# A change to a kernel

A Trainium2 kernel in raw Bass. Each change is traced through the code before it is run; then its result is given, and at the end why.

## The inputs

From the reference program:

~~~python
kernel_name = 'mk_gnn_ffn_d2_gnn_r16_1f936d'
~~~

The reference program's inputs, by name, type and shape:

~~~text
x: float32 [625, 512]
src: int32 [20000]
dst: int32 [20000]
L0_gnn_W_conv: float32 [512, 128]
L0_gnn_b_conv: float32 [128]
L0_gnn_W_lin: float32 [128, 512]
L0_gnn_b_lin: float32 [512]
L0_ffn_Wa: float32 [3, 160, 160]
L0_ffn_ba: float32 [3, 160]
L0_ffn_Ws: float32 [3, 160, 160]
L0_ffn_bs: float32 [3, 160]
L1_gnn_W: float32 [3, 512, 512]
L1_gnn_b: float32 [3, 512]
L1_ffn_Wr: float32 [15, 512]
L1_ffn_br: float32 [15]
L1_ffn_W1: float32 [16, 512, 2048]
L1_ffn_b1: float32 [16, 2048]
L1_ffn_W2: float32 [16, 2048, 512]
L1_ffn_b2: float32 [16, 512]
~~~

## The kernel

This version passes the check below. Parts that the changes do not touch are left out, as marked.

~~~python
from contextlib import ExitStack
import numpy as np
import concourse.bass as bass
from concourse import mybir
F32 = mybir.dt.float32
BF16 = mybir.dt.bfloat16
F16 = mybir.dt.float16
I32 = mybir.dt.int32
U32 = mybir.dt.uint32
ALU = mybir.AluOpType
ACT = mybir.ActivationFunctionType
AX = mybir.AxisListType
N_NODES, DIM, N_EDGES = 625, 512, 20000
NCH = 5
NC = N_NODES // NCH
KD = DIM // 128
HALF = (N_NODES + 1) // 2
NPAD = 2 * HALF
HALVES = ((0, HALF), (HALF, N_NODES))
EPS = 1e-5
RING = 4
GROUP = RING * NC
EG = N_EDGES // GROUP
# ... lines 24 to 28 left out
GM, GT = 128, GE - 128
CASES = 4
# ... lines 31 to 33 left out
NE, HID = 16, 2048
MH = HID // 128
SA, SB_ = 64, 32
ROWS = SA + SB_
FIXED = 2
MORE = (N_NODES - 1) // SA
# ... lines 40 to 46 stand in the diff
        ctx.enter_context(nc.allow_non_contiguous_dma(reason="small bias columns"))
        def sb(name, shape, dt=F32):
            return ctx.enter_context(nc.sbuf_tensor(name, shape, dt))
        def sem(name):
            return ctx.enter_context(nc.semaphore(name))
        w1_sb = [sb(f"w1_{b}", [128, KD, HID]) for b in range(2)]
        w2_sb = [sb(f"w2_{b}", [128, MH, DIM]) for b in range(2)]
        xs = sb("xs", [128, NCH, DIM])
        xn = sb("xn", [128, NCH, DIM])
        XT = sb("XT", [128, 4 * NPAD])
        H = sb("H", [128, NCH * DIM])
        FB = sb("FB", [128, 4 * NPAD])
        C = sb("C", [128, NCH, NPAD])
        G = sb("G", [128, KD * DIM])
        ident = sb("ident", [128, 128])
# ... lines 62 to 67 left out
        iota = sb("iota", [128, NPAD], F16)
# ... lines 69 to 81 left out
        small = sb("small", [128, 760])
        ranges = sb("ranges", [1, 3, NCH], I32)
        npairs_t = sb("npairs_t", [1, 1], I32)
        home = small[:, 728:744]
        thr = small[:, 640:656]
# ... lines 87 to 92 stand in the diff
        assert RING * (SW + DW) // 2 <= 1512
        loops = G[:, 0:NCH * NC].bitcast(BF16)
        ident16 = loops[0:NC, GROUP:GROUP + NC]
        wconv = H[:, 1880:1880 + DIM].rearrange("p (k n) -> p k n", k=KD)
# ... lines 97 to 122 left out
        fold = FB[:, DIM:DIM + 16]
        lgT = FB[:, 640:640 + N_NODES]
        wr_nat = XT[0:15, 1280:1280 + DIM]
        h_sb = H[:, 0:3 * DIM].rearrange("p (t n) -> p t n", t=3)
        xT = [H[:, 1536 + b * KD * SA:1536 + (b + 1) * KD * SA].rearrange("p (k s) -> p k s", k=KD) for b in range(2)]
# ... lines 128 to 145 stand in the diff
            names = " ".join(f"d{i}" for i in range(len(dims)))
            if len(dims) > 1:
                v = v.rearrange(f"p ({names}) -> p {names}", **{f"d{i}": d for i, d in enumerate(dims)})
            return v
        leaf = sv(150, NCH, NE)
        keys = sv(716, NCH)
        oh16 = small[:, 230:230 + NCH * NE // 2].bitcast(BF16).rearrange("p (c e) -> p c e", e=NE)
        s_edges, s_x, s_wconv, s_blin, s_cols = (sem(n) for n in ("edges_in", "x_in", "wconv_in", "blin_in", "cols_in"))
        s_wlin, s_ffnw, s_win, s_gw, s_bg2 = (sem(n) for n in ("wlin_in", "ffnw_in", "win_in", "gnnw_in", "bg2_in"))
        s_w1 = [sem(f"w1_in{b}") for b in range(2)]
        s_w2 = [[sem(f"w2_in{b}_{q}") for q in range(4)] for b in range(2)]
        s_iota, s_ident, s_rev, s_ones, s_loops, s_winz = (sem(n) for n in
            ("iota_ready", "ident_ready", "rev_ready", "ones_ready", "loops_ready", "win_cleared"))
        s_pool = sem("pool_chain")
        s_wz = sem("ffn_weights_cleared")
        s_dve = sem("dve_chain")
        s_var, s_std, s_ln = sem("var_ready"), sem("std_ready"), sem("layernorm_ready")
        s_tp, s_tpc = sem("transposed"), sem("transposed_copied")
        s_h0, s_h0c = sem("h0_ready"), sem("h0_copied")
        s_onehot, s_used = sem("onehot_ready"), sem("onehot_used")
        s_er, s_mm, s_ecol, s_mmrow, s_range = (sem(n) for n in ("edge_floats", "group_min_max", "edge_columns", "min_max_rows", "ranges_ready"))
        s_near, s_dhot, s_go = sem("square_distances"), sem("target_onehot_ready"), sem("group_start")
        s_blk, s_h0s = sem("block_counted"), sem("h0_scaled")
        s_sq, s_disc, s_ct, s_turned, s_A = (sem(n) for n in
            ("sqrt_degree_ready", "inverse_ready", "block_scaled", "block_turned", "adjacency_ready"))
        s_agg0, s_agg0c, s_lin, s_x1 = sem("agg0_ready"), sem("agg0_copied"), sem("lin_ready"), sem("x1_ready")
# ... lines 172 to 178 stand in the diff
        s_lg, s_oh, s_rank, s_table = (sem(n) for n in ("logits", "onehot16", "ranks", "table_ready"))
# ... lines 180 to 193 stand in the diff
        def rows16(n):
            return ((0, n // 16 * 16), (n // 16 * 16, n))
        n_ffnw = [0]
        @block.sync
        def _(sp):
            for i, e in enumerate((src, dst)):
                sp.dma_start(ei[:, i, :], e.rearrange("(g e) -> g e", e=GROUP)).then_inc(s_edges, 16)
            xv = x.rearrange("(c p) d -> p c d", p=NC)
            for a, b in rows16(NC):
                sp.dma_start(xs[a:b, :, :], xv[a:b]).then_inc(s_x, 16)
            sp.dma_start(wconv, Wconv.rearrange("(k p) n -> p k n", p=128)).then_inc(s_wconv, 16)
            sp.wait_ge(s_wz, 1)
            sp.dma_start(bconv_c[:, :], bconv.rearrange("(p a) -> p a", a=1)).then_inc(s_cols, 16)
            for l in range(2):
                sp.dma_start(bg_c[:, l, :], bg[l, :].rearrange("(k p) -> p k", p=128)).then_inc(s_cols, 16)
            sp.dma_start(br_b[0:NC, :], br.rearrange("(a n) -> a n", a=1).to_broadcast([NC, 15])).then_inc(s_cols, 16)
# ... lines 210 to 228 left out
            sp.wait_ge(s_winz, 1)
            for q, (w, b) in enumerate(((Wa, ba), (Ws, bs))):
                for s in range(2):
                    for f0, i0 in ((0, 0), (2, 35)):
                        for f in range(2):
                            r = 2 * (f0 + f) + s
                            sp.dma_start(win[r:r + 1, 2 * q + s, :], w[0, :, i0 + f:i0 + f + 1].rearrange("o a -> a o")).then_inc(s_win, 16)
                    sp.dma_start(win[8 + s:9 + s, 2 * q + s, :], b[0:1, :]).then_inc(s_win, 16)
            for b in range(2):
                for k in range(KD):
                    sp.dma_start(w1_sb[b][:, k, :], W1[b, k * 128:(k + 1) * 128, :]).then_inc(s_w1[b], 16)
                for q in range(4):
                    sp.dma_start(w2_sb[b][:, 4 * q:4 * q + 4, :],
                                 W2[b, q * DIM:(q + 1) * DIM, :].rearrange("(p m) n -> p m n", p=128)).then_inc(s_w2[b][q], 16)
            sp.wait_ge(s_blk, NCH)
            sp.dma_start(blin_b[0:NC, :], blin.rearrange("(a n) -> a n", a=1).to_broadcast([NC, DIM])).then_inc(s_blin, 16)
            sp.wait_ge(s_h0, 2)
            sp.dma_start(wlin, Wlin).then_inc(s_wlin, 16)
            sp.wait_ge(s_y3, 3)
            for l in range(3):
                if l:
                    sp.wait_ge(s_gh, NCH * l)
                sp.dma_start(Gw, Wg[l].rearrange("(k p) n -> p k n", p=128)).then_inc(s_gw, 16)
                if l == 0:
# ... lines 253 to 259 stand in the diff
                for b in range(2):
                    done = 2 * p + b + 1
                    e = sp.value_load(tab[0:1, bass.ds(done + 1, 1)], min_val=0, max_val=NE - 1)
                    for k in range(KD):
                        if k < KD - 1:
                            sp.wait_ge(s_w1u, (done - 1) * (KD - 1) + k + 1)
                        else:
                            sp.wait_ge(s_h, done * 2)
                        sp.dma_start(w1_sb[b][:, k, :], W1[bass.ds(e, 1), k * 128:(k + 1) * 128, :].rearrange("a p n -> (a p) n")).then_inc(s_w1[b], 16)
                    for q in range(4):
# ... lines 270 to 280 stand in the diff
            def link(ins):
                n[0] += 1
                ins.then_inc(s_pool, 1)
                pool.wait_ge(s_pool, n[0])
            nc.gpsimd.iota(iota_i[:, :], pattern=[[1, NPAD]], base=0, channel_multiplier=0).then_inc(s_iota, 1)
            nc.gpsimd.iota(part_i, pattern=[[0, 1]], base=0, channel_multiplier=1)
            nc.gpsimd.iota(rev_i, pattern=[[0, NCH * 4], [-1, 16]], base=16, channel_multiplier=0).then_inc(s_rev, 1)
# ... lines 288 to 297 left out
            nc.gpsimd.memset(S[:, :, NPAD:SW], 1.0).then_inc(s_ones, 1)
            link(nc.gpsimd.memset(loops[:, :], 0.0))
            nc.gpsimd.affine_select(out=ident16, in_=ident16, compare_op=ALU.not_equal, fill=1.0, base=0,
                                    pattern=[[-1, NC]], channel_multiplier=1).then_inc(s_loops, 1)
            nc.gpsimd.memset(G[:, 1024:1024 + 4 * GE], 0.0).then_inc(s_winz, 1)
            pool.wait_ge(s_blk, NCH)
# ... lines 304 to 309 stand in the diff
            def sqrt_var(batches=ALL_CHUNKS):
                for first, end in batches:
                    batch_no[0] += 1
                    act.wait_ge(s_var, batch_no[0])
                    nc.scalar.activation(rstd[0:NC, first:end], rstd[0:NC, first:end], ACT.Sqrt).then_inc(s_std, 1)
            tp_no = [0]
            def copy_chunk(c, bank):
                tp_no[0] += 1
                act.wait_ge(s_tp, tp_no[0])
                nc.scalar.activation(XTn[:, :, c * NC:(c + 1) * NC], P[:, bank, 0:KD * NC].rearrange("p (k n) -> p k n", k=KD),
                                     ACT.Copy).then_inc(s_tpc, 1)
# ... lines 321 to 326 left out
            def target_onehots(t):
# ... lines 328 to 331 left out
                with act.Fori(0, length) as u:
                    act.wait_ge(s_dhot, (base + u) * ACT_D + ACT_D)
                    act.sem_inc(s_go, 1)
# ... lines 335 to 402 left out
            nc.scalar.activation(lgT[:, 0:4 * NC], P[:, 7, 0:4 * NC], ACT.Copy).then_inc(s_lgc, 1)
            copy_chunk(4, 6)
            nc.scalar.activation(rstd[0:1, 0:1], ones[0:1, 0:1], ACT.Gelu)
            act.sem_inc(s_ycp, 1)
            act.wait_ge(s_table, 1)
            last = act.value_load(npairs_t[0:1, 0:1], min_val=NE // 2 - 1, max_val=MAX_PAIRS - 1)
            def tile_out(p, b, end=False):
                i = 2 * p + b
                more = end and b == 0
                act.wait_ge(s_bTc, i + 1)
# ... lines 413 to 419 left out
                if more:
                    act.wait_ge(s_hTB, 1)
                    for m in range(MH):
                        c = 4 * (m % 4) + m // 4
# ... lines 424 to 435 stand in the diff
            for b in range(2):
                tile_out(last, b, end=True)
        @block.tensor
        def _(pe):
# ... lines 440 to 444 left out
            for i in range(2):
                for j in range(RING):
                    at = (i * RING + j) * EG
# ... lines 448 to 450 left out
            for i in range(2):
                mm = nc.tensor.matmul(P[0:1, 7, i * EG:(i + 1) * EG], stats[0:EG, 0, i:i + 1], ident[0:EG, 0:EG], start=True, stop=True)
            mm.then_inc(s_mmrow, 1)
# ... lines 454 to 488 left out
            def conv_chunk(c, bank, at):
                pe.wait_ge(s_tpc, c + 1)
                for k in range(KD):
                    mm = nc.tensor.matmul(P[0:NC, bank, at:at + 128], XTn[:, k, c * NC:(c + 1) * NC],
# ... lines 493 to 498 left out
            for k in range(5):
                bank, at = (6, k * 128) if k < 4 else (7, 128)
# ... lines 501 to 529 left out
            for c in range(NCH):
                for i, (a, b) in enumerate(HALVES):
                    mm = nc.tensor.matmul(P[:, 2 + i, 0:b - a], h0[0:NC, c, :], C[0:NC, c, a:b], start=(c == 0), stop=(c == NCH - 1))
# ... lines 533 to 548 left out
            for g in range(4 * NT):
# ... lines 550 to 557 left out
                if layer == 0:
                    w = win[:, t, 0:GM] if t < CASES else win_tail.rearrange("p c n -> p (c n)")
                    mm = nc.tensor.matmul(bank, w, fT[:, a:b], start=True, stop=True)
                elif t < CASES:
                    tail = slice(t * GT, (t + 1) * GT)
                    nc.tensor.matmul(bank, wmid[:, t // 2, :], ffn_features(0, t)[:, a:b], start=True, stop=False)
                    mm = nc.tensor.matmul(bank, wmid[tail, 2, :], ffn_features(0, CASES)[tail, a:b], start=False, stop=True)
                else:
                    nc.tensor.matmul(bank, wmid[:, 4, :], ffn_features(0, CASES)[:, a:b], start=True, stop=False, skip_group_check=True)
                    for c in range(CASES):
                        mm = nc.tensor.matmul(P[c * GT:(c + 1) * GT, g % 8, 0:b - a], wmid[:, 3, c * GT:(c + 1) * GT],
                                              ffn_features(0, c)[:, a:b], start=False, stop=True, skip_group_check=True)
                mm.then_inc(s_fm, 1)
            for h, (a, b) in enumerate(HALVES):
# ... lines 572 to 574 left out
                for t in range(NT):
                    mm = nc.tensor.matmul(P[0:2 * CASES, 4 + h, 0:b - a], w3_T[:, t, :], ffn_features(1, t)[:, a:b],
# ... lines 577 to 586 left out
            def gnn_h(l, first=False):
                pe.wait_ge(s_gw, 16 * (l + 1))
                for c in range(NCH):
                    if first:
                        pe.wait_ge(s_tpc, NCH + c + 1)
                    for k in range(KD):
                        if not first and c == 0 and k in (0, KD - 1):
                            pe.wait_ge(s_gac, l * (2 * KD) - (2 if k == 0 else 0))
                        mm = nc.tensor.matmul(P[0:NC, c, :], XTn[:, k, c * NC:(c + 1) * NC], Gw[:, k, :], start=(k == 0), stop=(k == KD - 1))
                    mm.then_inc(s_gh, 1)
            gnn_h(0, first=True)
            with pe.Fori(0, 2) as l:
                for g in range(2 * KD):
                    m, (a, b) = g // 2, HALVES[g % 2]
                    for c in range(NCH):
                        if g == 0:
                            pe.wait_ge(s_ghc, l * NCH + c + 1)
                        mm = nc.tensor.matmul(P[:, (5 + g) % 8, 0:b - a], Hn[0:NC, c, m * 128:(m + 1) * 128], C[0:NC, c, a:b],
# ... lines 605 to 607 left out
            for t in range(NCH):
                for c in range(NCH):
                    if t == 0:
                        pe.wait_ge(s_ghc, 2 * NCH + c + 1)
                    mm = nc.tensor.matmul(P[0:NC, (5 + t) % 8, :], C[0:NC, c, t * NC:(t + 1) * NC], Hn[0:NC, c, :],
                                          start=(c == 0), stop=(c == NCH - 1))
                mm.then_inc(s_ga, 1)
            def logits(bank, a, b):
                for k in range(KD):
                    mm = nc.tensor.matmul(P[32 * k:32 * (k + 1), bank, 0:b - a], wr_T[:, k, :], XTn[:, k, a:b], start=True, stop=True)
# ... lines 618 to 620 left out
            for c in range(4):
                pe.wait_ge(s_ln, 3 * NCH + c + 1)
# ... lines 623 to 625 left out
            pe.wait_ge(s_ln, 4 * NCH)
# ... lines 627 to 639 left out
            for j in range(NCH):
                mm = nc.tensor.matmul(P[:, 6, (j + 1) * NE:(NCH + 1) * NE], ones16[0:NC, :],
                                      oh16[0:NC, j:j + 1, :].to_broadcast([NC, NCH - j, NE]), start=False, stop=(j == NCH - 1), skip_group_check=True)
            mm.then_inc(s_rank, 1)
            pe.wait_ge(s_b1, 16)
# ... lines 645 to 684 stand in the diff
                w1b = w1_sb[b][:, :, :].rearrange("p k (q n) -> p k q n", q=4)
                def first_a(h, k):
                    for g in range(2):
                        mm = nc.tensor.matmul(P[g * SA:(g + 1) * SA, h, :], xT[b][:, k, :], w1a[:, k, h, g],
                                              start=(k == 0), stop=(k == KD - 1))
                    if k == KD - 1:
                        mm.then_inc(s_h, 1)
                    elif h == 1:
                        mm.then_inc(s_w1u, 1)
                def first_b(k):
                    for g in range(4):
                        mm = nc.tensor.matmul(P[g * SB_:(g + 1) * SB_, 2, :], xTB[:, k, :], w1b[:, k, g],
                                              start=(k == 0), stop=(k == KD - 1))
                    if k == KD - 1:
                        mm.then_inc(s_hB, 1)
                def turn(to, h):
                    for j in range(4):
                        t = nc.tensor.transpose(P[:, to, j * 128:(j + 1) * 128], h_sb[:, h, j * 128:(j + 1) * 128], ident[:, :])
                    return t
                for k in range(KD):
# ... lines 705 to 711 stand in the diff
                        first_b(k)
# ... lines 713 to 732 stand in the diff
                            mm = nc.tensor.matmul(P[g * SA:(g + 1) * SA, 7, 0:256], hT[:, m, :], w2_sb[b][:, m, g * 256:(g + 1) * 256],
# ... lines 734 to 763 stand in the diff
                    mm.then_inc(s_l2B, 1)
# ... lines 765 to 785 stand in the diff
            def link(ins):
                n[0] += 1
                ins.then_inc(s_dve, 1)
                dve.wait_ge(s_dve, n[0])
            tt, ts, stt = nc.vector.tensor_tensor, nc.vector.tensor_scalar, nc.vector.scalar_tensor_tensor
            dve.wait_ge(s_edges, 32)
            link(nc.vector.tensor_copy(er, ei))
            dve.sem_inc(s_er, 1)
            nc.vector.tensor_reduce(stats[0:EG, 0, 0:1], er[:, 1, :], AX.X, ALU.min)
            nc.vector.tensor_reduce(stats[0:EG, 0, 1:2], er[:, 1, :], AX.X, ALU.max).then_inc(s_mm, 1)
# ... lines 796 to 804 left out
            first = iota[0:1, 0:NCH * NC].rearrange("p (t n) -> p t n", n=NC)[:, :, 0:1].to_broadcast([1, NCH, EG])
# ... lines 806 to 821 left out
            link(ts(cnt, cnt, 1.0, None, ALU.max))
            dve.wait_ge(s_ones, 3)
            link(nc.vector.tensor_tensor_scan(cum5, ones[0:1, 0:NCH], cnt, 0.0, ALU.mult, ALU.add))
            nc.vector.tensor_copy(ranges[0:1, 0, :], lo)
# ... lines 826 to 835 stand in the diff
                lo_g = dve.value_load(ranges[0:1, 0, t:t + 1], min_val=0, max_val=EG - 1)
                length = dve.value_load(ranges[0:1, 1, t:t + 1], min_val=1, max_val=EG)
                base = dve.value_load(ranges[0:1, 2, t:t + 1], min_val=0, max_val=NCH * EG)
                even = t * NC - t % 2
                with dve.Fori(0, length) as u:
# ... lines 841 to 850 left out
            def norm(chunk_ready=None, batches=ALL_CHUNKS):
                for first, end in batches:
                    for c in range(first, end):
                        if chunk_ready:
                            chunk_ready(c)
                        last = nc.vector.bn_stats(stats[0:NC, c, :], xs[0:NC, c, :])
                    link(last)
                    for c in range(first, end):
                        last = nc.vector.bn_aggr(mv[0:NC, c, :], stats[0:NC, c, :])
# ... lines 860 to 881 left out
            for c in range(NCH):
                last = tt(xs[0:NC, c, :], xs[0:NC, c, :], blin_b[0:NC, :], ALU.add)
# ... lines 884 to 919 left out
            ts(y3T[:, 0:HALF], P[0:2 * CASES, 4, 0:HALF], b3_c[:, 0:1], None, ALU.add).then_inc(s_y3c, 1)
# ... lines 921 to 935 left out
            tt(xs[0:NC, :, 128:160], xs[0:NC, :, 128:160], oh[0:NC].rearrange("p (c s) n -> p c (s n)", s=2), ALU.add)
            link(tt(xs[0:NC, :, 160:161], xs[0:NC, :, 160:161], car[0:NC, :].unsqueeze(2), ALU.add))
            norm()
            with dve.Fori(0, 3) as l:
                for c in range(NCH):
# ... lines 941 to 946 stand in the diff
                link(tt(xn[0:NC, c, :], P[0:NC, (5 + c) % 8, :], bg2_b[0:NC, :], ALU.add))
                stt(xs[0:NC, c, :], xn[0:NC, c, :], 0.0, xs[0:NC, c, :], ALU.max, ALU.add).then_inc(s_x3, 1)
                dve.wait_ge(s_x3, c + 1)
            norm(x3_chunk, LAST_CHUNKS)
            dve.wait_ge(s_lgT, 2)
            nc.vector.tensor_copy(lgT[:, 4 * NC:N_NODES], P[:, 0, 0:NC]).then_inc(s_lgc, 1)
# ... lines 953 to 959 left out
            for d in range(4):
# ... lines 961 to 963 left out
                if d == 0:
                    nc.vector.tensor_copy(right[:, :, :, 1], here)
                    link(ts(right[:, :, :, 0], here, -1.0, 1.0, ALU.mult, ALU.add))
                else:
# ... lines 968 to 973 stand in the diff
            cmpo = sv(518, TAB + 2 - NE, NE)
            more, last2, tmp = small[:, 744:750], small[:, 750:751], small[:, 752:756]
            ts(thr[:, :], iota[:, 0:16], float(SA), None, ALU.mult)
            dve.wait_ge(s_rank, 1)
# ... lines 978 to 998 left out
            tt(sel[0:NC], iota[0:NC, 0:SA].unsqueeze(1).to_broadcast([NC, NCH, SA]),
               le[0:NC, :].unsqueeze(2).to_broadcast([NC, NCH, SA]), ALU.is_equal).then_inc(s_sel, 1)
# ... lines 1001 to 1005 left out
            nc.vector.tensor_copy(eid[:, 0:NE], iota[:, 0:NE])
            link(nc.vector.tensor_reduce(tmp[:, 0:1], top[:, :], AX.X, ALU.add))
            link(tt(cmpo[:], cnt16[:, :].unsqueeze(1).to_broadcast([128, TAB + 2 - NE, NE]),
                    iota[:, 0:TAB + 2 - NE].unsqueeze(2).to_broadcast([128, TAB + 2 - NE, NE]), ALU.is_le))
# ... lines 1010 to 1016 stand in the diff
            link(nc.vector.tensor_reduce(tmp[:, 1:2], row, AX.X, ALU.add))
            link(tt(one, one, at2, ALU.subtract))
            tt(tmp[:, 2:3], tmp[:, 1:2], tmp[:, 0:1], ALU.subtract)
            link(tt(tmp[:, 3:4], last2, tmp[:, 0:1], ALU.subtract))
            link(stt(pos, one, tmp[:, 3:4], iota[:, 0:TAB + 2], ALU.mult, ALU.add))
            link(stt(eidf, one, tmp[:, 2:3], eid, ALU.mult, ALU.add))
            nc.vector.tensor_copy(tab[0:1, :], eidf[0:1, :]).then_inc(s_table, 1)
            link(ts(row, pos, float(NE), float(SB_), ALU.min, ALU.mult))
# ... lines 1025 to 1053 stand in the diff
                for t in range(2):
# ... lines 1055 to 1092 stand in the diff
def kernel(**inputs):
    import numpy as _np
    import concourse.bacc as _bacc
    from concourse import mybir as _mybir
# ... lines 1097 to 1107 left out
~~~

## The check

Each version is built for the chip and then run in the instruction-level simulator with its race detector on. The run must end, and the outputs must be finite and agree with the reference within bounds. A version can fail by a data race, a semaphore race, a deadlock, NaN or inf, wrong values, a read of memory that it has not written, or a refusal by the build. The simulator fills memory that was never written with NaN and refuses most reads of bytes that still belong to an earlier tile.

## Change 1, to the kernel above

~~~diff
--- before.py
+++ after.py
@@ -40,7 +40,7 @@
 MAX_PAIRS = NE // 2 + -(-MORE // 2)
 TAB = 2 * MAX_PAIRS
 ROUND = 12582912.0
-FREE_BANKS = ((0, 1), (2, 5), (3, 4), (6, 7))
+EMPTY = 8192.0
 def build(nc, x, src, dst, Wconv, bconv, Wlin, blin, Wa, ba, Ws, bs, Wg, bg, Wr, br, W1, b1, W2, b2, out):
     ctx = ExitStack()
     with ctx:
@@ -87,6 +87,7 @@
         tab = small[0:1, 684:684 + TAB + 2].bitcast(I32)
         offs = small[:, 518:518 + (TAB + 2) * NCH].rearrange("p (t c) -> p t c", c=NCH)
         P = ctx.enter_context(nc.psum_tensor("P", [128, 8, 512], F32))
+        x_dram = nc.dram_tensor("normed_rows", [N_NODES, DIM], F32, kind="Internal").ap()
         sqd = H[:, 1512:1512 + ACT_D * DW // 2].bitcast(BF16).rearrange("p (r n) -> p r n", r=ACT_D)
         S = H[:, 0:RING * SW // 2].bitcast(BF16).rearrange("p (r n) -> p r n", r=RING)
         D = H[:, RING * SW // 2:RING * (SW + DW) // 2].bitcast(BF16).rearrange("p (r n) -> p r n", r=RING)
@@ -128,18 +129,26 @@
         xTB = H[:, 2048:2048 + KD * SB_].rearrange("p (k s) -> p k s", k=KD)
         hT = FB[:, 0:MH * SA].rearrange("p (m s) -> p m s", m=MH)
         hTB = FB[:, MH * SA:MH * ROWS].rearrange("p (m s) -> p m s", m=MH)
-        y_sb = XT[:, 1024:1280]
-        y_sbB = XT[:, 1280:1280 + DIM]
+        y_sb = [XT[:, 1024 + b * 256:1280 + b * 256] for b in range(2)]
+        y_sbB = XT[:, 384:512]
         sel = XT[:, 1792:1792 + NCH * SA].rearrange("p (c s) -> p c s", c=NCH)
-        selB = XT[:, 0:NCH * SB_].rearrange("p (c s) -> p c s", c=NCH)
+        x_row = XT[:, 0:256]
+        x_rowB = XT[:, 256:384]
+        in_tile = C[:, :, :].rearrange("p c n -> p (c n)")[:, 0:(TAB + 2) * NCH].rearrange("p (t c) -> p t c", c=NCH)
+        tok_tile = C[:, :, :].rearrange("p c n -> p (c n)")[:, 160:160 + (TAB + 2) * NCH].rearrange("p (t c) -> p t c", c=NCH)
+        slots = C[:, :, :].rearrange("p c n -> p (c n)")[:, 320:320 + NCH * SA].rearrange("p (c s) -> p c s", c=NCH)
+        slotsB = C[:, :, :].rearrange("p c n -> p (c n)")[:, 640:640 + NCH * SB_].rearrange("p (c s) -> p c s", c=NCH)
+        rows_f = C[:, :, :].rearrange("p c n -> p (c n)")[:, 800:800 + 2 * (TAB + 2)].rearrange("p (a t) -> p a t", a=2)
+        rows_i = C[:, :, :].rearrange("p c n -> p (c n)")[:, 860:860 + 2 * (TAB + 2)].bitcast(I32).rearrange("p (a t) -> p a t", a=2)
+        row_in, row_inB, row_outB, *row_out = (C[:, :, :].rearrange("p c n -> p (c n)")[:, 920 + i:921 + i].bitcast(I32) for i in range(5))
+        spos = C[:, :, :].rearrange("p c n -> p (c n)")[:, 930:930 + NCH]
         b1_nat = G[0:4 * NE, 0:DIM]
-        b1T = G[:, 512:768]
-        bT = [G[:, 768 + b * MH:768 + (b + 1) * MH] for b in range(2)]
-        b2_sb = G[0:NE, 1024:1024 + DIM]
-        bsel = G[0:NE, 1536:1536 + SA]
-        maps = C[:, :, :].rearrange("p c n -> p (c n)")
-        key_row, slot_of, slot_ofB = (maps[:, i * NPAD:i * NPAD + N_NODES] for i in range(3))
-        part, part64, part32, part_t = (small[:, 756 + i:757 + i] for i in range(4))
+        b1T = G[:, 512:512 + NE * (MH + 1)].rearrange("p (e m) -> p e m", e=NE)
+        b1T_flat = G[:, 512:512 + NE * (MH + 1)]
+        bT = [G[:, 800 + b * (MH + 1):800 + (b + 1) * (MH + 1)] for b in range(2)]
+        b2_rows = G[:, 1024:1024 + DIM]
+        part, half_of, quarter_of, part_t = (small[:, 756 + i:757 + i] for i in range(4))
+        token = small[:, 721:721 + NCH]
         def sv(at, *dims):
             n = int(np.prod(dims))
             v = small[:, at:at + n]
@@ -172,7 +181,7 @@
         s_feat, s_fT, s_fTc, s_wmid, s_wmidc = (sem(n) for n in ("feat_ready", "featT", "featT_copied", "wmid_T", "wmid_copied"))
         s_fm, s_fd, s_fa, s_y3 = sem("ffn_mm"), sem("ffn_dve_copied"), sem("ffn_act_copied"), sem("ffn_out_ready")
         s_fTz = sem("inputs_cleared")
-        s_sel, s_selB = sem("tile_selector_ready"), sem("more_selector_ready")
+        s_sel = sem("tile0_selector_ready")
         s_y3c, s_wint = sem("ffn_out_copied"), sem("win_tail_copied")
         s_xsum = sem("x1_plus_norm")
         s_gh, s_ghc, s_ga, s_gac, s_x3 = (sem(n) for n in ("gnn_h", "gnn_h_copied", "gnn_agg", "gnn_agg_copied", "x3_ready"))
@@ -180,14 +189,17 @@
         s_wrz, s_fold, s_lgT, s_lgc = (sem(n) for n in ("router_cleared", "fold_ready", "logits_by_feature", "logits_copied"))
         s_b2, s_b1, s_b1T, s_b1Tc = (sem(n) for n in
             ("b2_in", "b1_in", "b1_transposed", "b1_copied"))
-        s_krow, s_slot, s_bsel, s_comb, s_add = (sem(n) for n in
-            ("key_rows", "slot_map_ready", "bias_selector_ready", "rows_combined", "rows_added"))
+        s_b2z, s_xst, s_ost, s_slots, s_rows, s_idx = (sem(n) for n in
+            ("b2_cleared", "normed_stored", "x3_stored", "slots_ready", "slot_rows", "row_numbers"))
+        s_xr, s_xrB, s_rowB = sem("tile_rows_in"), sem("more_rows_in"), sem("more_cleared")
+        s_yst, s_ystB = [sem(f"tile_out_stored{b}") for b in range(2)], sem("more_out_stored")
+        s_ycpB, s_rin, s_held, s_yfree = sem("more_out_copied"), sem("row_numbers_picked"), sem("gpsimd_held"), sem("tile_out_free")
+        s_xrow, s_xrowc = sem("tile0_rows"), sem("tile0_rows_copied")
         s_xT, s_xTc = sem("tile_transposed"), sem("tile_copied")
         s_h, s_hc, s_hT, s_gelu, s_l2 = (sem(n) for n in ("hidden_bank", "hidden_copied", "hidden_transposed", "gelu_done", "expert_out"))
         s_bTc, s_ycp, s_w1u = sem("tile_bias_copied"), sem("y_copied"), sem("w1_rows_used")
         s_xTB, s_xTBc, s_hB, s_hBc, s_hTB, s_geluB, s_l2B = (sem(n) for n in ("more_transposed",
             "more_copied", "more_hidden", "more_hidden_copied", "more_hidden_transposed", "more_gelu", "more_out"))
-        s_fin, s_out = sem("final_ready"), sem("out_stored")
         block = ctx.enter_context(nc.Block())
         ALL_CHUNKS = ((0, NCH),)
         LAST_CHUNKS = ((0, 3), (3, 4), (4, 5))
@@ -253,7 +265,15 @@
                     sp.dma_start(bg2_b[0:NC, :], bg[2:3, :].to_broadcast([NC, DIM])).then_inc(s_bg2, 16)
             sp.wait_ge(s_gh, NCH * 3)
             sp.dma_start(b1_nat, b1.rearrange("e (q n) -> (e q) n", q=4)).then_inc(s_b1, 16)
-            sp.dma_start(b2_sb, b2).then_inc(s_b2, 16)
+            sp.wait_ge(s_b2z, 1)
+            sp.dma_start(b2_rows[0:NE, :], b2).then_inc(s_b2, 16)
+            for c in range(NCH):
+                sp.wait_ge(s_x3, c + 1)
+                for a, b in rows16(NC):
+                    sp.dma_start(out[c * NC + a:c * NC + b, :], xs[a:b, c, :]).then_inc(s_ost, 16)
+                sp.wait_ge(s_ln, 3 * NCH + c + 1)
+                for a, b in rows16(NC):
+                    sp.dma_start(x_dram[c * NC + a:c * NC + b, :], xn[a:b, c, :]).then_inc(s_xst, 16)
             sp.wait_ge(s_table, 1)
             last = sp.value_load(npairs_t[0:1, 0:1], min_val=NE // 2 - 1, max_val=MAX_PAIRS - 1)
             with sp.Fori(0, last) as p:
@@ -270,11 +290,6 @@
                         sp.wait_ge(s_l2, 4 * (done - 1) + q + 1)
                         sp.dma_start(w2_sb[b][:, 4 * q:4 * q + 4, :],
                                      W2[bass.ds(e, 1), q * DIM:(q + 1) * DIM, :].rearrange("a (p m) n -> p (a m) n", p=128)).then_inc(s_w2[b][q], 16)
-            for c in range(NCH):
-                sp.wait_ge(s_fin, c + 1)
-                for i, (a, b) in enumerate(rows16(NC)):
-                    sp.dma_start(out[c * NC + a:c * NC + b, :], xs[a:b, c, :]).then_inc(s_out, 16)
-            sp.wait_ge(s_out, 16 * 2 * NCH)
         @block.gpsimd
         def _(pool):
             n = [0]
@@ -304,6 +319,58 @@
             nc.gpsimd.memset(fT, 0.0).then_inc(s_fTz, 1)
             pool.wait_ge(s_fTc, 1)
             nc.gpsimd.tensor_tensor(xs[0:NC, :, :], xs[0:NC, :, :], xn[0:NC, :, :], ALU.add).then_inc(s_xsum, 1)
+            pool.wait_ge(s_gh, NCH * 3)
+            nc.gpsimd.memset(b2_rows, 0.0).then_inc(s_b2z, 1)
+            pool.sem_inc(s_yfree, 2)
+            pool.wait_ge(s_xst, 16 * 2 * NCH)
+            pool.wait_ge(s_table, 1)
+            last = pool.value_load(npairs_t[0:1, 0:1], min_val=NE // 2 - 1, max_val=MAX_PAIRS - 1)
+            pool.wait_ge(s_idx, 2)
+            def hold(sem, value):
+                pool.wait_ge(sem, value)
+                pool.sem_inc(s_held, 1)
+            def pick(to, which, i, count):
+                nc.gpsimd.tensor_copy(to, rows_i[:, which, bass.ds(i, 1)]).then_inc(s_rin, 1)
+                hold(s_rin, count)
+            def gather(i, count):
+                pick(row_in, 0, i, count)
+                nc.gpsimd.indirect_dma_start(out=x_row, out_offset=None, in_=x_dram.rearrange("t (g n) -> (t g) n", g=2),
+                                             in_offset=bass.IndirectOffsetOnAxis(ap=row_in, axis=0),
+                                             bounds_check=2 * N_NODES - 1, oob_is_err=False).then_inc(s_xr, 16)
+            def scatter(i, b, count):
+                pick(row_out[b], 0, i, count)
+                nc.gpsimd.indirect_dma_start(out=out.rearrange("t (g n) -> (t g) n", g=2),
+                                             out_offset=bass.IndirectOffsetOnAxis(ap=row_out[b], axis=0), in_=y_sb[b], in_offset=None,
+                                             bounds_check=2 * N_NODES - 1, oob_is_err=False, compute_op=ALU.add).then_inc(s_yst[b], 16)
+            pool.wait_ge(s_xT, 1)
+            gather(1, 1)
+            pick(row_inB, 1, 2 * last, 2)
+            pool.wait_ge(s_rowB, 1)
+            nc.gpsimd.indirect_dma_start(out=x_rowB, out_offset=None, in_=x_dram.rearrange("t (g n) -> (t g) n", g=4),
+                                         in_offset=bass.IndirectOffsetOnAxis(ap=row_inB, axis=0),
+                                         bounds_check=4 * N_NODES - 1, oob_is_err=False).then_inc(s_xrB, 16)
+            pool.wait_ge(s_ost, 16 * 2 * NCH)
+            with pool.Fori(0, last) as p:
+                for b in range(2):
+                    i = 2 * p + b
+                    hold(s_xT, i + 2)
+                    gather(i + 2, 2 * i + 3)
+                    hold(s_ycp, i + 2)
+                    scatter(i, b, 2 * i + 4)
+                    hold(s_yst[b], 16 * p + 16)
+                    pool.sem_inc(s_yfree, 1)
+            hold(s_ycp, 2 * last + 2)
+            scatter(2 * last, 0, 4 * last + 3)
+            pick(row_outB, 1, 2 * last, 4 * last + 4)
+            pool.wait_ge(s_ycpB, 1)
+            nc.gpsimd.indirect_dma_start(out=out.rearrange("t (g n) -> (t g) n", g=4),
+                                         out_offset=bass.IndirectOffsetOnAxis(ap=row_outB, axis=0), in_=y_sbB, in_offset=None,
+                                         bounds_check=4 * N_NODES - 1, oob_is_err=False, compute_op=ALU.add).then_inc(s_ystB, 16)
+            hold(s_ycp, 2 * last + 3)
+            scatter(2 * last + 1, 1, 4 * last + 5)
+            for b in range(2):
+                hold(s_yst[b], 16 * last + 16)
+            pool.wait_ge(s_ystB, 16)
         @block.scalar
         def _(act):
             batch_no = [0]
@@ -424,12 +491,12 @@
                         g = nc.scalar.activation(hTB[:, m, :], P[:, 0, c * SB_:(c + 1) * SB_], ACT.Gelu, bias=bT[b][:, m:m + 1])
                         if m % 4 == 3:
                             g.then_inc(s_geluB, 1)
+                act.wait_ge(s_yfree, i + 1)
                 act.wait_ge(s_l2, 4 * i + 4)
+                nc.scalar.activation(y_sb[b], P[:, 7, 0:256], ACT.Copy).then_inc(s_ycp, 1)
                 if more:
                     act.wait_ge(s_l2B, 1)
-                    for g in range(4):
-                        nc.scalar.activation(y_sbB[g * SB_:(g + 1) * SB_, g * 128:(g + 1) * 128], P[g * SB_:(g + 1) * SB_, 5, 0:128], ACT.Copy)
-                nc.scalar.activation(y_sb, P[:, 7, 0:256], ACT.Copy).then_inc(s_ycp, 1)
+                    nc.scalar.activation(y_sbB, P[:, 5, 0:128], ACT.Copy).then_inc(s_ycpB, 1)
             with act.Fori(0, last) as p:
                 for b in range(2):
                     tile_out(p, b)
@@ -645,40 +712,33 @@
             for r in range(4):
                 t = nc.tensor.transpose(P[:, 5, r * 4 * NE:(r + 1) * 4 * NE], b1_nat.rearrange("p (n r) -> p r n", r=4)[:, r, :], ident[0:4 * NE, 0:4 * NE])
             t.then_inc(s_b1T, 1)
-            def select(i):
-                pe.wait_ge(s_sel, i + 1)
-                for k in range(KD):
-                    for c in range(NCH):
-                        mm = nc.tensor.matmul(P[:, 6, k * SA:(k + 1) * SA], xn[0:NC, c, k * 128:(k + 1) * 128], sel[0:NC, c, :],
-                                              start=(c == 0), stop=(c == NCH - 1))
-                mm.then_inc(s_xT, 1)
+            def turn_rows(i):
+                for j in range(2):
+                    t = nc.tensor.transpose(P[:, 6, 256 + j * 128:256 + (j + 1) * 128], x_row[:, j * 128:(j + 1) * 128], ident[:, :])
+                t.then_inc(s_xT, 1)
             keep_warm(4, xn[0:NC, 0, :], bank=4)
-            select(0)
+            pe.wait_ge(s_sel, 1)
             for c in range(NCH):
-                mm = nc.tensor.matmul(P[:, 2 + 2 * (c // 4), (c % 4) * NC:(c % 4 + 1) * NC], keys[0:NC, c:c + 1].to_broadcast([NC, 128]),
-                                      ident[0:NC, 0:NC], start=True, stop=True)
-            mm.then_inc(s_krow, 1)
-            pe.wait_ge(s_b2, 16)
+                for g in range(2):
+                    mm = nc.tensor.matmul(P[g * SA:(g + 1) * SA, 6, 0:256], sel[0:NC, c, :], xn[0:NC, c, g * 256:(g + 1) * 256],
+                                          start=(c == 0), stop=(c == NCH - 1))
+            mm.then_inc(s_xrow, 1)
+            pe.wait_ge(s_xrowc, 1)
+            turn_rows(0)
+            pe.wait_ge(s_slots, 1)
+            for which, n, at in ((0, SA, slots), (1, SB_, slotsB)):
+                for c in range(NCH):
+                    for g in range(128 // n):
+                        mm = nc.tensor.matmul(P[g * n:(g + 1) * n, 7, which * 32:which * 32 + TAB + 2], at[0:NC, c, :],
+                                              tok_tile[0:NC, :, c], start=(c == 0), stop=(c == NCH - 1), skip_group_check=True)
+            mm.then_inc(s_rows, 1)
             pe.wait_ge(s_table, 1)
             last = pe.value_load(npairs_t[0:1, 0:1], min_val=NE // 2 - 1, max_val=MAX_PAIRS - 1)
-            def combine(c, banks, more=False):
-                for g in range(2):
-                    mm = nc.tensor.matmul(P[0:NC, banks[g], 0:256], slot_of[g * SA:(g + 1) * SA, c * NC:(c + 1) * NC],
-                                          y_sb[g * SA:(g + 1) * SA, :], start=True, stop=not more, skip_group_check=more)
-                if more:
-                    for g in range(2):
-                        mm = nc.tensor.matmul(P[0:NC, banks[g], 0:256], slot_ofB[:, c * NC:(c + 1) * NC],
-                                              y_sbB[:, g * 256:(g + 1) * 256], start=False, stop=True, skip_group_check=True)
-                mm.then_inc(s_comb, 1)
+            pe.wait_ge(s_b2z, 1)
+            pe.wait_ge(s_b2, 16)
             def tile(p, b, end=False):
                 i = 2 * p + b
                 more = end and b == 0
-                def combine_last(c):
-                    if c == 0:
-                        pe.wait_ge(s_slot, i + 1)
-                        pe.wait_ge(s_ycp, i + 1)
-                    pe.wait_ge(s_add, 5 * i + c + 1)
-                    combine(c, (2, 5), more=end and b == 1)
                 pe.wait_ge(s_xTc, i + 1)
                 pe.wait_ge(s_w1[b], 16 * KD * (p + 1))
                 w1a = w1_sb[b][:, :, :].rearrange("p k (h g n) -> p k h g n", h=2, g=2)
@@ -705,7 +765,6 @@
                     first_a(0, k)
                 if more:
                     pe.wait_ge(s_xTBc, 1)
-                    pe.wait_ge(s_add, 5 * i + 1)
                 for k in range(KD):
                     first_a(1, k)
                     if more:
@@ -713,20 +772,18 @@
                     if k == 0:
                         pe.wait_ge(s_hc, 2 * i + 1)
                         turn(3, 0).then_inc(s_hT, 1)
-                if not more:
-                    combine_last(0)
+                pe.wait_ge(s_bTc, i + 1)
+                pe.wait_ge(s_ycp, i + 1)
+                for g in range(2):
+                    nc.tensor.matmul(P[g * SA:(g + 1) * SA, 7, 0:256], bT[b][:, MH:MH + 1].to_broadcast([128, SA]),
+                                     b2_rows[:, g * 256:(g + 1) * 256], start=True, stop=False)
+                if not (end and b):
+                    pe.wait_ge(s_xr, 16 * i + 16)
+                    turn_rows(i + 1)
                 pe.wait_ge(s_hc, 2 * i + 2)
                 turn(4, 1).then_inc(s_hT, 1)
-                if not (end and b):
-                    select(i + 1)
-                if not more:
-                    combine_last(1)
                 def second_a(q):
                     pe.wait_ge(s_w2[b][q], 16 * (p + 1))
-                    if q == 0:
-                        pe.wait_ge(s_bsel, i + 1)
-                        for g in range(2):
-                            nc.tensor.matmul(P[g * SA:(g + 1) * SA, 7, 0:256], bsel, b2_sb[:, g * 256:(g + 1) * 256], start=True, stop=False)
                     pe.wait_ge(s_gelu, 4 * i + q + 1)
                     for m in range(4 * q, 4 * q + 4):
                         for g in range(2):
@@ -734,30 +791,22 @@
                                                   start=False, stop=(m == MH - 1))
                     mm.then_inc(s_l2, 1)
                 def second_b(q):
+                    pe.wait_ge(s_geluB, q + 1)
                     if q == 0:
                         for g in range(4):
-                            nc.tensor.matmul(P[g * SB_:(g + 1) * SB_, 5, 0:128], bsel[:, 0:SB_], b2_sb[:, g * 128:(g + 1) * 128], start=True, stop=False)
-                    pe.wait_ge(s_geluB, q + 1)
+                            nc.tensor.matmul(P[g * SB_:(g + 1) * SB_, 5, 0:128], bT[b][:, MH:MH + 1].to_broadcast([128, SB_]),
+                                             b2_rows[:, g * 128:(g + 1) * 128], start=True, stop=False)
                     for m in range(4 * q, 4 * q + 4):
                         for g in range(4):
                             mm = nc.tensor.matmul(P[g * SB_:(g + 1) * SB_, 5, 0:128], hTB[:, m, :], w2_sb[b][:, m, g * 128:(g + 1) * 128],
                                                   start=False, stop=(m == MH - 1))
                     return mm
-                pe.wait_ge(s_ycp, i + 1)
                 second_a(0)
                 if more:
                     pe.wait_ge(s_hBc, 1)
                     turn(0, 2).then_inc(s_hTB, 1)
-                    combine_last(0)
                 for q in range(1, 4):
-                    if not more:
-                        combine_last(q + 1)
-                    elif q == 3:
-                        pe.wait_ge(s_add, 5 * i + 6)
                     second_a(q)
-                    if more and q < 3:
-                        combine_last(2 * q - 1)
-                        combine_last(2 * q)
                 if more:
                     for q in range(4):
                         mm = second_b(q)
@@ -765,21 +814,12 @@
             with pe.Fori(0, last) as p:
                 for b in range(2):
                     tile(p, b)
-            pe.wait_ge(s_selB, 1)
-            for k in range(KD):
-                for c in range(NCH):
-                    t = nc.tensor.matmul(P[:, 1, k * SB_:(k + 1) * SB_], xn[0:NC, c, k * 128:(k + 1) * 128], selB[0:NC, c, :],
-                                         start=(c == 0), stop=(c == NCH - 1))
+            pe.wait_ge(s_xrB, 16)
+            pe.wait_ge(s_hc, 4 * last)
+            t = nc.tensor.transpose(P[:, 1, 0:128], x_rowB, ident[:, :])
             t.then_inc(s_xTB, 1)
             for b in range(2):
                 tile(last, b, end=True)
-            pe.wait_ge(s_slot, 2 * last + 3)
-            pe.wait_ge(s_ycp, 2 * last + 3)
-            pe.wait_ge(s_add, 10 * last + 11)
-            for c in range(NCH):
-                if c == 4:
-                    pe.wait_ge(s_fin, 1)
-                combine(c, FREE_BANKS[c % 4])
         @block.vector
         def _(dve):
             n = [0]
@@ -826,10 +866,6 @@
             nc.vector.tensor_copy(ranges[0:1, 1, :], cnt)
             tt(ranges[0:1, 2, :], cum5, cnt, ALU.subtract).then_inc(s_range, 1)
             dve.wait_ge(s_range, 1)
-            link(ts(part_t, part, float(SA), None, ALU.is_ge))
-            link(stt(part64, part_t, -float(SA), part, ALU.mult, ALU.add))
-            link(ts(part_t, part64, float(SB_), None, ALU.is_ge))
-            link(stt(part32, part_t, -float(SB_), part64, ALU.mult, ALU.add))
             dve.sem_inc(s_used, RING)
             dve.sem_inc(s_dhot, ACT_D)
             def onehots(t):
@@ -941,6 +977,13 @@
                     dve.wait_ge(s_gh, l * NCH + c + 1)
                     ts(Hn[0:NC, c, :], P[0:NC, c, :], dis_c[0:NC, c:c + 1], None, ALU.mult).then_inc(s_ghc, 1)
             nc.vector.tensor_reduce(fold, ident[:, :].rearrange("p (k o) -> p o k", k=4)[:, 0:16, :], AX.X, ALU.add).then_inc(s_fold, 1)
+            link(ts(part_t, part, 32.0, None, ALU.is_ge))
+            ts(half_of, part, 64.0, -2.0, ALU.is_ge, ALU.add)
+            link(stt(quarter_of, part, 64.0, part_t, ALU.is_ge, ALU.add))
+            link(stt(quarter_of, part, 96.0, quarter_of, ALU.is_ge, ALU.add))
+            link(ts(quarter_of, quarter_of, -4.0, None, ALU.add))
+            link(ts(token, iota[:, 0:NCH], float(NC), part, ALU.mult, ALU.add))
+            ts(token, token, 1.0, None, ALU.add)
             dve.wait_ge(s_bg2, 16)
             def x3_chunk(c):
                 dve.wait_ge(s_ga, 4 * KD + c + 1)
@@ -968,6 +1011,7 @@
                     link(tt(right[:, :, :, 1], level[d][0:NC], here, ALU.mult))
                     link(tt(right[:, :, :, 0], level[d][0:NC], right[:, :, :, 1], ALU.subtract))
             nc.vector.tensor_copy(oh16[0:NC], leaf[0:NC]).then_inc(s_oh, 1)
+            nc.vector.memset(x_rowB, 0.0).then_inc(s_rowB, 1)
             cnt16, top, big, cap, jump, extra = (sv(230 + 16 * i, NE) for i in (3, 4, 5, 6, 7, 8))
             cmp, val, le = sv(374, NE, MORE), sv(518, NCH, NE), keys
             eid, pos, row, one, cmpq = (small[:, 374 + 28 * i:374 + 28 * (i + 1)] for i in range(5))
@@ -1010,7 +1054,7 @@
             link(nc.vector.tensor_reduce(eid[:, NE:TAB + 2], cmpo[:], AX.X, ALU.add))
             link(ts(eid, eid, float(NE - 1), None, ALU.min))
             at2 = cmpq
-            eidf, slotA, slotB = eid, pos, row
+            eidf = eid
             link(ts(at2, iota[:, 0:TAB + 2], last2, None, ALU.is_equal))
             ts(one, iota[:, 0:TAB + 2], tmp[:, 0:1], None, ALU.is_equal)
             link(tt(row, eid, at2, ALU.mult))
@@ -1025,29 +1069,35 @@
             link(stt(one, pos, float(SA), row, ALU.mult, ALU.add))
             link(tt(offs[0:NC], keys[0:NC, :].unsqueeze(1).to_broadcast([NC, TAB + 2, NCH]),
                     one[0:NC, :].unsqueeze(2).to_broadcast([NC, TAB + 2, NCH]), ALU.subtract))
-            def selector(to, n, i, first):
-                off = small[0:NC, bass.ds(518 + i * NCH, NCH)]
-                return tt(to[0:NC], iota[0:NC, first:first + n].unsqueeze(1).to_broadcast([NC, NCH, n]),
-                          off.unsqueeze(2).to_broadcast([NC, NCH, n]), ALU.is_equal)
             dve.wait_ge(s_b1T, 1)
-            nc.vector.tensor_copy(b1T.rearrange("p (e r) -> p r e", r=4), P[:, 5, 0:256].rearrange("p (r e) -> p r e", r=4)).then_inc(s_b1Tc, 1)
+            nc.vector.tensor_copy(b1T[:, :, 0:MH].rearrange("p e (q r) -> p e q r", r=4),
+                                  P[:, 5, 0:256].rearrange("p (r e q) -> p e q r", r=4, q=4))
+            nc.vector.tensor_copy(b1T[:, :, MH], ident[:, 0:NE]).then_inc(s_b1Tc, 1)
             def copy_inputs(i, b):
                 dve.wait_ge(s_xT, i + 1)
-                nc.vector.tensor_copy(xT[b], P[:, 6, 0:KD * SA].rearrange("p (k s) -> p k s", k=KD)).then_inc(s_xTc, 1)
+                nc.vector.tensor_copy(xT[b].rearrange("p (g j) s -> p j g s", g=2),
+                                      P[:, 6, 256:512].rearrange("p (j g s) -> p j g s", j=2, g=2)).then_inc(s_xTc, 1)
             dve.wait_ge(s_table, 1)
+            dve.wait_ge(s_xrow, 1)
+            nc.vector.tensor_copy(x_row, P[:, 6, 0:256]).then_inc(s_xrowc, 1)
             copy_inputs(0, 0)
-            selector(sel, SA, 1, 0).then_inc(s_sel, 1)
+            link(ts(in_tile[0:NC], offs[0:NC], 0.0, None, ALU.is_ge))
+            link(stt(in_tile[0:NC], offs[0:NC], float(ROWS), in_tile[0:NC], ALU.is_lt, ALU.mult))
+            link(tt(offs[0:NC], offs[0:NC], in_tile[0:NC], ALU.mult))
+            link(nc.vector.tensor_reduce(spos[0:NC, :], offs[0:NC].rearrange("p t c -> p c t"), AX.X, ALU.add))
+            tt(tok_tile[0:NC], in_tile[0:NC], token[0:NC, :].unsqueeze(1).to_broadcast([NC, TAB + 2, NCH]), ALU.mult)
+            tt(slots[0:NC], iota[0:NC, 0:SA].unsqueeze(1).to_broadcast([NC, NCH, SA]),
+               spos[0:NC, :].unsqueeze(2).to_broadcast([NC, NCH, SA]), ALU.is_equal)
+            tt(slotsB[0:NC], iota[0:NC, SA:ROWS].unsqueeze(1).to_broadcast([NC, NCH, SB_]),
+               spos[0:NC, :].unsqueeze(2).to_broadcast([NC, NCH, SB_]), ALU.is_equal).then_inc(s_slots, 1)
+            dve.wait_ge(s_rows, 1)
+            for which, per, of in ((0, 2.0, half_of), (1, 4.0, quarter_of)):
+                v = P[:, 7, which * 32:which * 32 + TAB + 2]
+                link(ts(rows_f[:, which, :], v, 0.5, EMPTY, ALU.is_lt, ALU.mult))
+                link(stt(rows_f[:, which, :], v, per, rows_f[:, which, :], ALU.mult, ALU.add))
+                ts(rows_i[:, which, :], rows_f[:, which, :], of, None, ALU.add).then_inc(s_idx, 1)
             dve.wait_ge(s_b1Tc, 1)
             last = dve.value_load(npairs_t[0:1, 0:1], min_val=NE // 2 - 1, max_val=MAX_PAIRS - 1)
-            dve.wait_ge(s_krow, 1)
-            nc.vector.tensor_copy(key_row[:, 0:4 * NC], P[:, 2, 0:4 * NC])
-            link(nc.vector.tensor_copy(key_row[:, 4 * NC:N_NODES], P[:, 4, 0:NC]))
-            ts(slotA, one, part64, None, ALU.add)
-            ts(slotB, one, part32, float(SA), ALU.add, ALU.add)
-            nc.vector.memset(XT[:, 1024:1280 + DIM], 0.0)
-            link(nc.vector.memset(slot_of, 0.0))
-            dve.sem_inc(s_slot, 1)
-            dve.sem_inc(s_add, 1)
             def tile_copies(p, b, end=False):
                 i = 2 * p + b
                 e = dve.value_load(tab[0:1, bass.ds(i, 1)], min_val=0, max_val=NE - 1)
@@ -1055,38 +1105,19 @@
                     dve.wait_ge(s_h, 2 * i + t + 1)
                     nc.vector.tensor_copy(h_sb[:, t, :].rearrange("p (r n) -> p r n", r=4), P[:, t, :].rearrange("p (n r) -> p r n", r=4)).then_inc(s_hc, 1)
                     if t == 0:
-                        nc.vector.tensor_copy(bT[b], b1T[:, bass.ds(e * MH, MH)]).then_inc(s_bTc, 1)
-                        ts(bsel, part[0:NE, :].to_broadcast([NE, SA]), eidf[0:NE, bass.ds(i, 1)], None, ALU.is_equal).then_inc(s_bsel, 1)
+                        nc.vector.tensor_copy(bT[b], b1T_flat[:, bass.ds(e * (MH + 1), MH + 1)]).then_inc(s_bTc, 1)
                 if end and b == 0:
                     dve.wait_ge(s_hB, 1)
                     nc.vector.tensor_copy(h_sb[:, 2, :].rearrange("p (r n) -> p r n", r=4), P[:, 2, :].rearrange("p (n r) -> p r n", r=4)).then_inc(s_hBc, 1)
                 if not (end and b):
                     copy_inputs(i + 1, 1 - b)
-                    if not (end and b == 0):
-                        selector(sel, SA, i + 2, 0).then_inc(s_sel, 1)
-                for c in range(NCH):
-                    dve.wait_ge(s_comb, 5 * i + c + 1)
-                    for g in range(2):
-                        half = xs[0:NC, c, g * 256:(g + 1) * 256]
-                        add = tt(half, half, P[0:NC, (2, 5)[g], 0:256], ALU.add)
-                    add.then_inc(s_add, 1)
-                if end and b == 0:
-                    ts(slot_ofB, key_row, slotB[:, bass.ds(i, 1)], None, ALU.is_equal)
-                ts(slot_of, key_row, slotA[:, bass.ds(i, 1)], None, ALU.is_equal).then_inc(s_slot, 1)
             with dve.Fori(0, last) as p:
                 for b in range(2):
                     tile_copies(p, b)
-            selector(selB, SB_, 2 * last, SA).then_inc(s_selB, 1)
             dve.wait_ge(s_xTB, 1)
             nc.vector.tensor_copy(xTB, P[:, 1, 0:KD * SB_].rearrange("p (k s) -> p k s", k=KD)).then_inc(s_xTBc, 1)
             for b in range(2):
                 tile_copies(last, b, end=True)
-            for c in range(NCH):
-                dve.wait_ge(s_comb, 10 * last + 11 + c)
-                for g in range(2):
-                    half = xs[0:NC, c, g * 256:(g + 1) * 256]
-                    add = tt(half, half, P[0:NC, FREE_BANKS[c % 4][g], 0:256], ALU.add)
-                add.then_inc(s_fin, 1)
 _INS = ["x", "src", "dst", "L0_gnn_W_conv", "L0_gnn_b_conv", "L0_gnn_W_lin", "L0_gnn_b_lin", "L0_ffn_Wa", "L0_ffn_ba",
         "L0_ffn_Ws", "L0_ffn_bs", "L1_gnn_W", "L1_gnn_b", "L1_ffn_Wr", "L1_ffn_br", "L1_ffn_W1", "L1_ffn_b1",
         "L1_ffn_W2", "L1_ffn_b2"]
~~~

### Trace

1. The hunks in order.
- `EMPTY` replaces `FREE_BANKS`. `x_dram` is a new internal DRAM tensor.
- XT gets `y_sb` (1024:1536, two buffers), `y_sbB` (384:512), `x_row` (0:256) and `x_rowB` (256:384).
- C gets `in_tile`, `tok_tile`, `slots`, `slotsB`, `rows_f`, `rows_i`, five index columns and `spos`.
- G gets `b1T` with 17 columns per expert, `bT` and `b2_rows`. `small` gets `token` 721:726.
- Semaphores are exchanged.
- Sync stores x3 into `out` and normed rows into `x_dram`. GpSimd clears `b2_rows`, gathers rows and scatter-adds results.
- Scalar copies outputs into `y_sb[b]`. TensorE swaps selection and combine matmuls for transposes and a slot table in bank 7. VectorE builds the row numbers.

2. Layout. MORE = 624//64 = 9, MAX_PAIRS = 13, TAB = 26, so tables have 28 entries. In C: 0:140, 160:300, 320:640, 640:800, 800:856, 860:916, 920:925, 930:935, all inside 3130 and disjoint. In G: `b1T` ends at 512+272 = 784, `bT` spans 800:834, `b2_rows` 1024:1536. Disjoint. VectorE writes these regions of C only after `dve.wait_ge(s_ga, 4 * KD + c + 1)` has covered the last aggregation.

3. Is `b2_rows` cleared while Gw is still read? `pool.wait_ge(s_gh, NCH * 3)` follows the last Gw matmul. Sync waits `s_b2z` before loading 16 rows; TensorE waits `s_b2z` and `s_b2`. Partitions 16 to 127 are zero, so the one-hot column `ident[:, 0:NE]` picks exactly b2[e].

4. b1 order: the transpose gives P[p, r*64+e*4+q]; the copy puts it at m = 4q+r, as before. Both VectorE copies into `b1T` finish before `dve.wait_ge(s_b1Tc, 1)`, and the later `b1T_flat` read has stride 17, matching.

5. Row numbers. `token` = 125c+p+1. `half_of` is -2 or -1, so 2v+half_of = 2*node+g. `quarter_of` is -4..-1, so 4v+quarter_of = 4*node+g. An empty slot gives about 8192, beyond 1249 and 2499, and is skipped by the bounds check. The layouts also agree: partition 64g+s of `x_row` holds columns 256g onward; the transposes give (j, g, s), and the copy sends that to k = 2g+j. For the extra rows, 32g+s gives k = g.

6. Tile 0. `sel` matmuls write two partition halves of bank 6; the halves are different quadrants, so their first-matmul flags do not clear each other, which is how the Trainium skill describes PSUM zero regions. VectorE copies after `s_xrow`; TensorE transposes after `s_xrowc`. `x_row` has all 128 partitions written.

7. Slot table in bank 7, columns 0:28 and 32:60. The group for `which=0` is complete before `which=1` clears bits; data stays. Could tile 0's bias matmul overwrite bank 7 before VectorE reads it? TensorE waits `s_bTc` 1, whose copy comes after the row-number instructions in VectorE's FIFO. Ordered.

8. GpSimd counts. `s_rin`: 1, 2, then 3 and 4 for i=0, 5 and 6 for i=1, then 4*last+3, +4, +5. Each matches one pick. `s_xr`: TensorE at tile i waits 16i+16; gather i+1 is the (i+1)th. At i=2*last it needs 2*last+1 gathers, and there are 1+2*last. `s_xT` reaches i+2 during tile i, which frees `x_row` for gather i+2. No cycle.

9. `y_sb`: `s_yfree` starts at 2; tile i waits i+1, so tile 2 needs the scatter of tile 0. The last tile needs 2*last+2, and that is the total. `s_ycp` begins at 1, tile i makes i+2, and TensorE's bias waits i+1. `s_yst[b]` ends at 16*last+16 on each side.

10. DRAM. Gathers follow `s_xst` 160 and scatters follow `s_ost` 160, both full totals of ten DMAs. At the end three accumulating scatters can be in flight together. Do they share bytes? The Trainium skill warns (DMA: Bandwidth & Descriptors) that an accumulate beside another access of the same bytes loses writes. Every token has one tile and one slot, so the rows differ; only a checker taking the whole of `out` per scatter would object.

11. Extra rows. `x_rowB` is zeroed, `s_rowB` is waited, then gathered; bank 1 is protected by `pe.wait_ge(s_hc, 4 * last)`. Is the zeroing ordered after the readers of XTn? VectorE passed `s_lgT` 2. TensorE lines 627 to 639 are left out, so a filler read of XT there cannot be excluded.

12. Slot positions. Tile starts are `pos*64 + min(pos,16)*32`: spacing 96 for positions below 16, then 64. The test is `offs >= 0` and `offs < ROWS` = 96 for all positions. For position 15 the window is 1440 to 1535, position 16 starts at 1536: clean. For position 16 the window is 1536 to 1631, while position 17 starts at 1600. A token with key 1610 lies in both; `spos` becomes 10+74 = 84, and it falls out of `slots`. Its row would be lost, giving wrong values. This needs two overflow tiles beyond the 16. The average load is 625/16 = 39 against 64 slots, with 96 for the biggest of experts 2 to 15. The printed lines do not give the routed counts; with at most one overflow tile nothing overlaps.

13. Stale rows: skipped rows of `x_row` keep finite values of an earlier tile, and their outputs are skipped by the scatter as well. No NaN.

14. Removed waits. `s_add`, `s_comb` and `s_slot` go together with their incrementers. Bank 2 for `first_b` and bank 5 for `second_b` no longer have combine readers. Bank 5's last reader is the `b1T` copy, before `s_bTc`.

15. Weighing. The riskiest new access is the reuse of `x_row` by the gather, closed by `hold(s_xT, i + 2)`. The remaining doubt is the 96-wide window of step 12, which depends on a routing with two or more overflow tiles, and less so the unordered final scatters. The forecast is a pass, with wrong values as the main alternative.

Verdict before the run: it passes the check (chance of passing: 66 in 100).

### Result

The version passed the check.

## Why change 1 passed

A near version failed with a data race:

~~~text
RaceCondition: Single-core race (core 0)
READ(G) without proper synchronization with prior op WRITE(G) which is Pool instruction #23, but this READ is only synchronized with Pool instructions through #22.
Prior Instruction I-363 :  PL Memset wait:S[gnn_h]>=15 out=[dt.float32@G_set+1024:[[2048, 128], [1, 512]]] mode=Const constant=0  update:S[b2_cleared]++1
Current Instruction I-2090 :  PE Matmult wait:S[y_copied]>=R[PE_tmp_2055] out=[dt.float32@P_set+3584:[[4096, 64], [1, 256]]] in=[dt.float32@G_set+1024:[[2048, 128], [1, 256]], dt.float32@G_set+816:[[2048, 128], [0, 64]]] start_tensor_calc=True stop_tensor_calc=False tile_size=(128, 64) tile_position=(0, 0) 
~~~

From that version to this one (the hunks that bear on the fault; 7 others are left out):

~~~diff
--- before.py
+++ after.py
@@ -732,4 +735,6 @@
             pe.wait_ge(s_table, 1)
             last = pe.value_load(npairs_t[0:1, 0:1], min_val=NE // 2 - 1, max_val=MAX_PAIRS - 1)
+            pe.wait_ge(s_b2z, 1)
+            pe.wait_ge(s_b2, 16)
             def tile(p, b, end=False):
                 i = 2 * p + b
~~~

The tightest place is the new bias operand `b2_rows`. GpSimd clears it with `nc.gpsimd.memset(b2_rows, 0.0).then_inc(s_b2z, 1)`. Sync then loads 16 rows of it. The bias matmuls that open each tile's groups in bank 7 read all 128 partitions of it.

The passing version orders both writers before any tile: `pe.wait_ge(s_b2z, 1)` and `pe.wait_ge(s_b2, 16)` stand ahead of `def tile`.

In the hunk shown, the near version lacked exactly these two lines; its seven other differing hunks are not printed. Its message names the pair: Pool memset I-363 writing G+1024 with `b2_cleared` incremented, and PE matmul I-2090 reading G+1024 and G+816 into P+3584, which is bank 7. G+816 is `bT[0]` column 16, the one-hot column. The waits just before that matmul are `s_bTc` and `s_ycp`, and the message says the read is synchronized with Pool only through #22, while the memset is #23.

The rule, that one engine's read of what another engine wrote needs a wait chain reaching the write's completion, fits what the message reports for this pair; the overview page of the Trainium skill agrees that engines synchronize only through semaphores. The missing `s_b2` wait likely left the b2 load unordered too; no message shows that.

On a chip. No chip run of this version is shown, and a pass in the simulator leaves that open.

The trace in hindsight. Step 3 decided the real risk: it followed the clear, the load and TensorE's two waits. Step 15 nevertheless ranked the reuse of `x_row` as the riskiest access and passed over `b2_rows`, where the near version raced.

The pass settles, under this checker, step 10's doubt about three scatters in flight and step 11's about the zeroing of `x_rowB`, which rested on left-out lines.

Step 12's window overlap remains in the passing version if the keys are laid out as it assumes; the lines building them are left out. Starts 1536 and 1600 with a 96-wide window do overlap, and 74+10 gives 84. These inputs did not expose it; other routings are not run.

To carry over. When an operand is moved to a region that one engine clears and a DMA then partly fills, check that the reading engine waits on a completion that covers both writers before its first read.
